# A change to a kernel

A Trainium2 kernel in raw Bass. Each change is traced through the code before it is run; then its result is given, and at the end why.

## The inputs

From the reference program:

~~~python
kernel_name = 'mk_conv_preact_d2_conv_nchw256_r4_b4fd0d'
~~~

The reference program's inputs, by name, type and shape:

~~~text
x: float32 [8, 64, 24, 24]
L0_conv_w_off: float32 [128, 64, 3, 3]
L0_conv_gamma: float32 [64]
L0_conv_beta: float32 [64]
L0_conv_w_pw: float32 [64, 64]
L1_conv_w1: float32 [8, 64]
L1_conv_b1: float32 [8]
L1_conv_w2: float32 [64, 8]
L1_conv_b2: float32 [64]
~~~

## The kernel

This version passes the check below. Parts that the changes do not touch are left out, as marked.

~~~python
import concourse.bass as bass
from concourse import mybir
from contextlib import ExitStack
def deform_conv_then_covariance_attention(nc, x, w_off, gamma, beta, w_pw, w1, b1, w2, b2, out):
    f32 = mybir.dt.float32
    i32 = mybir.dt.int32
    u32 = mybir.dt.uint32
    ALU = mybir.AluOpType
    ACT = mybir.ActivationFunctionType
    AXX = mybir.AxisListType.X
    MAX = bass.bass_isa.ReduceOp.max
    P = 128
    B, C, H, W = x.shape
    HID = w1.shape[0]
    T = B // 2
    PIX = H * W
    HH = H // 2
    Q = HH * W
    GR = W + 4
    GN = GR * GR
    GW = GR * (GR + 1)
    MR, MC = HH + 2, W + 2
# ... lines 23 to 31 stand in the diff
    TWO_BITS = 0x40000000
    STATS = 6
    x_pair = x.rearrange("(t par) c h w -> (par c) t (h w)", par=2)
    x_half = x.rearrange("b c (hh r) w -> hh c b (r w)", hh=2)
    out_half = out.rearrange("b c (hh r) w -> hh c b (r w)", hh=2)
    w_off_rows = w_off.rearrange("(c par) i kh kw -> par c (i kh kw)", par=2)
    ctx = ExitStack()
    with ctx:
        def sb(name, shape, dt=f32):
            return ctx.enter_context(nc.sbuf_tensor(name, shape, dt))
        def sem(name):
            return ctx.enter_context(nc.semaphore(name))
        xp_ = sb("x_pairs", [P, T, PIX])
        xh = sb("x_halves", [P, B, Q])
# ... lines 46 to 50 left out
        wpt = sb("w_pw_blocks", [P, P])
# ... lines 52 to 57 left out
        b2s = sb("b2_col", [P, 1])
        ident = sb("ident", [P, P])
# ... lines 60 to 69 stand in the diff
        eps = sb("eps", [P, 1])
        neg1 = sb("minus_one", [P, 1])
# ... lines 72 to 77 left out
        mv1 = sb("gn1_mean_var", [P, T, 2])
# ... lines 79 to 90 left out
        xd = sb("sampled", [P, B, Q])
# ... lines 92 to 118 left out
        mom = sb("bn_moments", [P, 2])
        g2 = sb("bn_channel", [P, 2])
# ... lines 121 to 135 stand in the diff
        S = sb("ns_s", [P, T, C])
        X = sb("ns_u_and_factor", [P, T, 1 + C])
        vv = sb("pooled", [P, 2, T])
        hd = sb("hidden", [HID, 2, T])
        att = sb("attention", [P, B])
        ar = sb("attention_rstd", [P, B])
        s1 = sb("out_scale", [P, B])
        c1 = sb("out_shift", [P, B])
        yo = sb("result", [P, B, Q])
        gmap_d = nc.dram_tensor("gmap_scratch", [B * C, GN], f32).ap()
        off_d = nc.dram_tensor("offset_scratch", [P * B * Q, 2], f32).ap()
        off_dv = off_d.rearrange("(p b q) k -> p b (q k)", p=P, b=B)
# ... lines 148 to 161 stand in the diff
        small_in = sem("small_inputs_in")
        wpn_zero = sem("w_pw_zeroed")
        pool_steps = sem("pool_steps")
        dve_steps = sem("dve_steps")
        act_steps = sem("act_steps")
# ... lines 167 to 171 left out
        wready = sem("weights_ready")
# ... lines 173 to 219 left out
        bn_mv = sem("bn_moments_ready")
        bn_ps = sem("bn_channel_in_psum")
# ... lines 222 to 244 stand in the diff
        q_ok = [sem(f"ns_factor_squared_ready_{k}") for k in range(2)]
        s_ps = sem("ns_next_s_in_psum")
# ... lines 247 to 253 left out
        out_scale_ok = sem("out_scale_ready")
# ... lines 255 to 257 left out
        class Steps:
            def __init__(self, eng, s, base=0, carrier=None):
                self.eng, self.s, self.base, self.n, self.carrier = eng, s, base, 0, carrier
            def then(self, ins):
                self.n = self.n + 1
                ins.then_inc(self.s, 1)
            def wait(self):
                self.eng.wait_ge(self.s, self.base + self.n)
                if self.carrier is not None:
                    self.eng.sem_inc(self.carrier, 1)
            def link(self, ins):
                self.then(ins)
                self.wait()
# ... lines 271 to 275 left out
        def windows(ap, n, step):
            return bass.AP(ap.tensor, ap.offset, [list(ap.ap[0]), [step, n]] + [list(d) for d in ap.ap[1:]])
        def a_level(g):
            t0, t1 = NS_HALF[g]
            return ps[:, Q_BANK[g], 0:(t1 - t0) * (1 + C)].rearrange("p (t c) -> p t c", c=1 + C)
        def b_level(g):
            t0, t1 = NS_HALF[g]
            return ps[:, S_BANK[g], 0:(t1 - t0) * (1 + C)].rearrange("p (t c) -> p t c", c=1 + C)
        def rows(ap):
            return ap.rearrange("p (r k) -> p r k", k=W)
# ... lines 286 to 291 stand in the diff
            sp.dma_start(xp_[:, 0, :], x_pair[:, 0, :]).then_inc(x_in[0], 16)
            sp.wait_ge(x_in[0], 16)
            for t in range(1, T):
                sp.dma_start(xp_[:, t, :], x_pair[:, t, :]).then_inc(x_in[t], 16)
            def copy_half_map(b):
                for hh in range(2):
# ... lines 298 to 317 left out
            for first, end in OUT_GROUPS:
# ... lines 319 to 321 left out
                for hh in range(2):
                    sp.dma_start(out_half[hh][:, first:end, :],
                                 yo[C * hh:C * hh + C, first:end, :]).then_inc(out_done, 16)
# ... lines 325 to 328 left out
        def _(pool):
            steps = Steps(pool, pool_steps)
            nc.gpsimd.memset(gmap[:, :, 0:2 * GR + 2], 0.0).then_inc(maps_zero, 1)
            nc.gpsimd.memset(gmap[:, :, (H + 1) * GR + 2:GW], 0.0).then_inc(maps_zero, 1)
            nc.gpsimd.memset(windows(gmap[:, :, 3 * GR - 2:3 * GR + 2], H - 1, GR), 0.0).then_inc(maps_zero, 1)
            whole = dict(allow_small_or_imprecise_dtypes=True)
            steps.link(nc.gpsimd.iota(iotaq[:], [[1, B * Q]], base=0, channel_multiplier=0, **whole))
            steps.link(nc.gpsimd.iota(iotag[:], [[1, W]], base=1, channel_multiplier=0, **whole))
            steps.link(nc.gpsimd.iota(f_row0[:], [[0, 1]], base=0, channel_multiplier=B * Q, **whole))
            steps.link(nc.gpsimd.iota(rowcol0[:, 1:2], [[0, 1]], base=1, channel_multiplier=0, **whole))
            for hh in range(2):
                half = slice(C * hh, C * hh + C)
# ... lines 341 to 346 stand in the diff
            for hh in range(2):
                half = slice(C * hh, C * hh + C)
                pool.dma_start(wpn[half, half], w_pw).then_inc(small_in, 16)
                pool.dma_start(w1n[:, hh, :], w1).then_inc(small_in, 16)
                pool.dma_start(w2n[half, :], w2).then_inc(small_in, 16)
                pool.dma_start(gb[half, 0:1], gamma.rearrange("(c k) -> c k", k=1)).then_inc(small_in, 16)
                pool.dma_start(gb[half, 1:2], beta.rearrange("(c k) -> c k", k=1)).then_inc(small_in, 16)
                pool.dma_start(b2s[half, :], b2.rearrange("(c k) -> c k", k=1)).then_inc(small_in, 16)
            pool.dma_start(b1s[:], b1.rearrange("(c k) -> c k", k=1)).then_inc(small_in, 16)
            pool.wait_ge(conv_ok, B - 1)
            for hh in range(2):
                pool.dma_start(xh[C * hh:C * hh + C], x_half[hh]).then_inc(xh_in, 16)
# ... lines 359 to 371 left out
            ch, at, q, row = (slp[:, j:j + 1] for j in range(4))
# ... lines 373 to 395 left out
        def _(act):
# ... lines 397 to 401 left out
            def normalised(b):
                t, src = b // 2, slice(C * (b % 2), C * (b % 2) + C)
# ... lines 404 to 443 left out
            nc.scalar.copy(wt[:, 3:6, :].rearrange("p a n -> p (a n)"), ps[:, 6, 0:3 * P]).then_inc(singles_ok, 1)
# ... lines 445 to 464 left out
            nc.scalar.activation(signs[:], excess[:], ACT.Sign, accum_out=counts[:, 0:1])
            act.wait_ge(wtrans, 3)
# ... lines 467 to 487 stand in the diff
            nc.scalar.activation(bnv[:, 0:1], bnv[:, 0:1], ACT.Sqrt, bias=eps[:], scale=-1.0).then_inc(bn_sd, 1)
            act.wait_ge(bn_ok, 1)
            for b in range(0, B, 2):
# ... lines 491 to 517 stand in the diff
            for k in range(ITERS - 1):
                act.wait_ge(q_ps, 2 * k + 2)
                nc.scalar.copy(X[:, T // 2:T], a_level(1)).then_inc(q_ok[1], 1)
                for g, (t0, t1) in enumerate(NS_HALF):
                    if k < ITERS - 2:
                        act.wait_ge(t_ok, 2 * k + g + 3)
# ... lines 524 to 529 stand in the diff
            act.wait_ge(att_ps, 1)
            nc.scalar.activation(att[:].rearrange("p (t par) -> p par t", par=2),
                                 pstat[:, 320:320 + B].rearrange("p (a n) -> p a n", a=2), ACT.Sigmoid,
                                 bias=b2s[:]).then_inc(att_ok, 1)
            act.wait_ge(out_scale_ok, 1)
            for b in range(OUT_SPLIT, B):
                nc.scalar.activation(yo[:, b, :], x1[:, b, :], ACT.Identity, bias=c1[:, b:b + 1],
                                     scale=s1[:, b:b + 1]).then_inc(yo_ok[1], 1)
        @block.tensor
        def _(pe):
            mm = nc.tensor.matmul
            def stay_busy(n, bank):
                for _ in range(n):
                    mm(ps[:, bank, 0:P], ident[:], ident[:], start=True, stop=True)
            def gn1_group(g, t0, t1):
# ... lines 545 to 547 left out
                mm(pstat[:, 2 * t0:2 * t0 + n], pairm[:], rhs, start=True, stop=True).then_inc(gn1_ps, 1)
# ... lines 549 to 559 left out
            for at, (first, second) in enumerate(((0, 3), (1, 4), (2, 5), (6, 6), (7, 7), (8, 8))):
                tap_to(lower, 5 + at // 3, at % 3, first)
                last = tap_to(upper, 5 + at // 3, at % 3, second)
                if at % 3 == 2:
                    last.then_inc(wtrans, 1)
            def conv(b, par, between=None):
# ... lines 566 to 571 left out
                def tile(par_out, chunk, rows, slot, first, start, stop):
                    out = slice(C * par_out, C * par_out + C)
                    at = first + 2 * GR * (NP * chunk + 1 - par_out)
# ... lines 575 to 583 left out
                for kx in range(3):
                    for par_out in range(2):
                        for chunk in range(2):
                            last = tile(par_out, chunk, slice(C * chunk, C * chunk + C), 3 + kx,
                                        (2 - chunk) * GR + kx + 2, start=False, stop=(kx == 2))
                last.then_inc(conv_ok, 1)
# ... lines 590 to 594 left out
            pe.wait_ge(small_in, 16 * 13)
# ... lines 596 to 603 stand in the diff
            last.then_inc(places_ps, 1)
            pe.wait_ge(wready, 1)
            pe.wait_ge(counts_ok, 1)
# ... lines 607 to 677 stand in the diff
                    for par in range(2):
                        h = slice(C * par, C * par + C)
# ... lines 680 to 692 stand in the diff
                    if k == 1:
                        pe.wait_ge(u_ok, g + 1)
                    products(g, a_level(g), factor, with_u).then_inc(q_ps, 1)
                for g in range(2):
                    pe.wait_ge(q_ok[g], k + 1)
                    if k:
                        pe.wait_ge(s_ok, 2 * k + g - 1)
# ... lines 700 to 706 stand in the diff
                    last = mm(pstat[h, 216 + t:217 + t], factor[h, t], X[h, t, 0:1], start=True, stop=True)
            last.then_inc(vec_ps, 1)
            pe.wait_ge(vec_ok, 1)
            mm(pstat[0:HID, 256:256 + B], w1t[:], vv[:].rearrange("p a n -> p (a n)"), start=True,
# ... lines 711 to 715 left out
        def _(dve):
            v = nc.vector
            steps = Steps(dve, dve_steps)
            link, then, wait = steps.link, steps.then, steps.wait
            v.memset(ones[:], 1.0).then_inc(ones_ok, 1)
            for j in range(32):
                last = v.memset(lane[:, j:j + 1], float(j))
# ... lines 723 to 725 left out
            wait()
            link(v.transpose(lanet[:], lane[:]))
            for q in range(0, P, 32):
                blk = slice(q, q + 32)
                last = v.tensor_tensor(ident[blk, blk], lane[blk], lanet[blk], ALU.is_equal)
            last.then_inc(consts, 1)
# ... lines 732 to 737 left out
            def over(m, k):
                g = m[:].rearrange("p (g k) -> p g k", k=k)
# ... lines 740 to 756 stand in the diff
                    for k in range(2):
                        then(v.bn_stats(st1[:, t, k, :], xp_[:, t, Q * k:Q * k + Q]))
                wait()
                for t in range(t0, t1):
                    last = v.bn_aggr(mv1[:, t, :], st1[:, t].rearrange("p a n -> p (a n)"))
                last.then_inc(gn1_mv, 1)
            def gn1_scale(g, t0, t1):
# ... lines 764 to 768 left out
                v.scalar_tensor_tensor(v1[:, t0:t1], view[:, :, 1], 0.5, dev, ALU.mult, ALU.add).then_inc(gn1_v, 1)
# ... lines 770 to 777 left out
            v.tensor_scalar(interior(0, C, 1, 2), xp_[0:C, 0, :].rearrange("p (r k) -> p r k", k=W), r1[0:C, 0:1],
                            nb1[0:C, 0:1], ALU.mult, ALU.add).then_inc(first_shift_ok, 1)
            dve.wait_ge(wtrans, 1)
            v.tensor_copy(wt[:, 0:3, :].rearrange("p a n -> p (a n)"), ps[:, 5, 0:3 * P]).then_inc(pairs_ok, 1)
            later_constants()
            gn1_mean_var(1, T)
            def differences(b, par):
                dve.wait_ge(half_map_in[b], 32)
                v.tensor_tensor(dx[:, par], hmap[:, b, :, 1:MC], hmap[:, b, :, 0:MC - 1],
                                ALU.subtract).then_inc(dx_ok, 1)
            def image_step(b, par, ahead=True, current=True, before=True, between=None):
# ... lines 789 to 812 left out
                if current:
# ... lines 814 to 820 left out
                    v.tensor_tensor(h[:, 0:2], h[:, 0:2], windows(off[:, b, :, 1], 2, 0), ALU.mult).then_inc(along, 1)
                if before:
                    dve.wait_ge(across, 2 * b)
                    v.tensor_tensor(xd[:, b - 1], vd[:], g[:, 1], ALU.add).then_inc(image_done, 1)
                if current:
                    dve.wait_ge(along, 4 * b + 2)
                    v.tensor_tensor(rows(h[:, 1]), rows(h[:, 1]), hmap[:, b, 1:1 + HH, 1:1 + W],
                                    ALU.add).then_inc(along, 1)
                    dve.wait_ge(chosen, 2 * b + 2)
                    v.tensor_tensor(h[:, 0], h[:, 0], mrow[:, par], ALU.add).then_inc(along, 1)
# ... lines 831 to 835 left out
            def locate_slot():
# ... lines 837 to 845 left out
                then(v.tensor_scalar(chans, chans, float(C * (B - 1)), None, ALU.min))
                link(v.tensor_scalar(place, place, float(Q - 1), None, ALU.min))
                v.scalar_tensor_tensor(gidx[:, 1:2], in_seven, chans, chan[:], ALU.max, ALU.add).then_inc(rows_ok, 1)
                then(v.tensor_scalar(at_seven, code, float(B * Q - 1), None, ALU.min))
                link(v.scalar_tensor_tensor(at_first, chans, float(Q) / C, place, ALU.mult, ALU.add))
# ... lines 851 to 859 stand in the diff
            image_step(B - 1, 1, ahead=False, between=locate_slot)
# ... lines 861 to 868 left out
            at, row, col, img, rr = (sl[:, j:j + 1] for j in range(5))
            def find_slot(steps):
                link, then = steps.link, steps.then
# ... lines 872 to 876 left out
                v.scalar_tensor_tensor(gidx[:, 1:2], img, float(C), chan[:], ALU.mult, ALU.add).then_inc(rows_ok, 1)
# ... lines 878 to 881 left out
            def sample_slot(n, steps):
# ... lines 883 to 886 left out
                for k in range(2):
                    last = v.tensor_scalar(tent[:, k, :], iotag[:], slr[:, k:k + 1], None, ALU.subtract)
# ... lines 889 to 894 left out
                link(v.tensor_tensor(inner, inner, tent[:, 1:2, :].broadcast_to([P, H, W]), ALU.mult))
                link(v.reduce_sum(slrow[:], inner, AXX))
                link(v.scalar_tensor_tensor(spare[:, 0:W], slrow[:], 1.0, tent[:, 0, :], ALU.mult, ALU.mult,
# ... lines 898 to 903 stand in the diff
                first = Steps(dve, after_steps)
# ... lines 905 to 909 left out
                v.reduce_sum(count[:], yof, AXX).then_inc(count_ok, 1)
# ... lines 911 to 931 left out
            link, then, wait = late.link, late.then, late.wait
# ... lines 933 to 941 left out
            v.tensor_tensor(mom[:, 0:1], mom[:, 0:1], slval[:], ALU.add)
            v.scalar_tensor_tensor(mom[:, 1:2], slval[:], slval[:], mom[:, 1:2], ALU.mult, ALU.add).then_inc(bn_mv, 1)
            def put_slot(b0, b1):
                v.copy_predicated(xd[:, b0:b1].rearrange("p b q -> p (b q)"),
                                  mask[:, b0:b1].rearrange("p b q -> p (b q)").bitcast(i32),
# ... lines 947 to 953 stand in the diff
            dve.wait_ge(bn_sd, 1)
            link(v.reciprocal(bnv[:, 1:2], bnv[:, 0:1]))
            link(v.tensor_tensor(bnv[:, 1:2], bnv[:, 1:2], gb[:, 0:1], ALU.mult))
# ... lines 957 to 1025 stand in the diff
                t0, t1 = NS_HALF[0]
                dve.wait_ge(q_ps, 2 * k + 1)
                v.tensor_copy(X[:, t0:t1], a_level(0)).then_inc(q_ok[0], 1)
                for g, (t0, t1) in enumerate(NS_HALF):
                    dve.wait_ge(s_ps, 2 * k + g + 1)
                    v.scalar_tensor_tensor(X[:, t0:t1, 1:1 + C], b_level(g)[:, :, 1:1 + C], -0.5,
                                           windows(id15[:], t1 - t0, 0), ALU.mult, ALU.add).then_inc(t_ok, 1)
                    if k == 0:
                        v.tensor_copy(X[:, t0:t1, 0], b_level(g)[:, :, 0]).then_inc(u_ok, 1)
            dve.wait_ge(vec_ps, 1)
            dve.wait_ge(sn_ok, 1)
            for par in range(2):
                h = slice(C * par, C * par + C)
# ... lines 1039 to 1049 stand in the diff
                                ALU.add).then_inc(yo_ok[0], 1)
_INS = ['x', 'L0_conv_w_off', 'L0_conv_gamma', 'L0_conv_beta', 'L0_conv_w_pw',
# ... lines 1052 to 1070 left out
~~~

## The check

Each version is built for the chip and then run in the instruction-level simulator with its race detector on. The run must end, and the outputs must be finite and agree with the reference within bounds. A version can fail by a data race, a semaphore race, a deadlock, NaN or inf, wrong values, a read of memory that it has not written, or a refusal by the build. The simulator fills memory that was never written with NaN and refuses most reads of bytes that still belong to an earlier tile.

## Change 1, to the kernel above

~~~diff
--- before.py
+++ after.py
@@ -23,9 +23,9 @@
     NP = HH // 2
     BANK = 512
     TP = Q // 3
+    CHUNKS = 3 * B
     MAGIC = 1.5 * 2.0 ** 23
     ITERS = 5
-    G2 = B // 2
     OUT_GROUPS = ((0, 3), (3, B))
     OUT_SPLIT = 5
     EPS = 1e-5
@@ -60,10 +60,9 @@
         lane = sb("lane", [P, 32])
         lanet = sb("lane_of_partition", [P, 32])
         pairm = sb("sum_of_group_pair", [P, P])
-        halfm = sb("mean_of_halves", [P, P])
-        halfd = sb("deviation_from_halves", [P, P])
-        quadm = sb("mean_of_group_halves", [P, P])
-        quadd = sb("deviation_from_group_halves", [P, P])
+        halfs = sb("sum_of_halves", [P, P])
+        blockones = sb("ones_per_image", [P, P])
+        wst = sb("w_pw_stacked", [P, C])
         ones = sb("ones", [P, P])
         id64 = sb("ident_per_image", [P, C])
         id15 = sb("ident_times_1_5", [P, C])
@@ -121,15 +120,21 @@
         bnv = sb("bn_scalars", [P, 4])
         xr = sb("relu_out", [P, B, Q])
         x1 = sb("x1", [P, B, Q])
-        st3 = sb("gn2_stats", [P, B, 6])
-        mv3 = sb("gn2_mean_var", [P, B, 2])
-        g3 = sb("gn2_group", [P, 3, B, 2])
-        q3 = sb("gn2_second_moment", [P, B])
-        r3 = sb("gn2_rstd", [P, B])
-        nc3 = sb("gn2_center", [P, B])
-        xn = sb("centered", [P, B, Q])
-        xt = sb("centered_t", [TP, T, 3, 2, 2, C])
-        dg = sb("second_moment_share", [P, B])
+        xmean = sb("minus_x_mean", [P, B])
+        xt = sb("x1_t", [TP, CHUNKS, P])
+        rsum = sb("relu_sums", [P, B])
+        srn = sb("sum_rows", [B, C])
+        sapart = sb("sum_rows_apart", [B, B, C])
+        mc = sb("x1_mean", [P, T])
+        dev2 = sb("mean_deviation_squared", [P, T])
+        dprod = sb("diagonal_products", [P, T, C])
+        dsum = sb("second_moments", [P, T])
+        q3 = sb("gn2_moment", [P, T])
+        v3 = sb("gn2_var", [P, T])
+        sd3 = sb("gn2_std", [P, T])
+        rhs3 = sb("rstd_diagonals_and_shares", [P, T * C + T])
+        vals = sb("rstd_and_mean_offset", [P, 2, T])
+        nat = sb("rstd_and_mean_offset_per_half", [P, 2, B])
         tr = sb("trace", [P, T])
         rtr = sb("one_over_trace", [P, T])
         snorm = sb("sqrt_norm", [P, T])
@@ -148,14 +153,15 @@
         ps = ctx.enter_context(nc.psum_tensor("ps", [P, 8, BANK], f32))
         pstat = ps[:, 4, :]
         NS_HALF = ((0, T // 2), (T // 2, T))
-        Q_BANK, S_BANK = (0, 3), (1, 2)
-        X1_BANK = (0, 1, 2, 3, 5, 6, 7, 0)
-        X1_ACT = (0, 4, 5, 6)
-        COV_BANK = (7, 3)
-        pcov = [ps[:, bank, 0:T // 2 * P].rearrange("p (t c) -> p t c", c=P) for bank in COV_BANK]
+        Q_BANK, S_BANK = (2, 3), (6, 7)
+        XT_BANK = (0, 1, 2, 3, 5, 6)
+        XT_ACT = (1, 3, 5)
+        NAT_GROUPS = ((0, 5), (5, 10), (10, 15), (15, 18), (18, 21), (21, 24))
+        NAT_BANK = (5, 0, 1, 5, 0, 1)
+        pcov = ps[:, 7, 0:T * C].rearrange("p (t c) -> p t c", c=C)
+        prow = ps[:, 3, 0:T * C].rearrange("p (t c) -> p t c", c=C)
+        ptrace = ps[:, 3, T * C:T * C + T]
         places = pstat[:, 224:224 + Q]
-        var3 = pstat[:, 128:128 + B]
-        stat3 = pstat[:, 64:64 + 6 * B].rearrange("p (m b k) -> p m b k", m=3, b=B)
         x_in = [sem(f"x_tile_in_{t}") for t in range(T)]
         xh_in = sem("x_halves_in")
         w_in = sem("w_off_in")
@@ -222,23 +228,31 @@
         bn_v = sem("bn_var_ready")
         bn_sd = sem("bn_std_ready")
         bn_ok = sem("bn_scale_ready")
+        halfs_ok = sem("sum_of_halves_ready")
+        mean_ps = sem("x_mean_in_psum")
+        xc_ok = sem("x_centered")
         xr_ok = sem("relu_out_ready")
-        pw_ok = sem("pointwise_in_psum")
-        x1_stats_ok = sem("x1_statistics_taken")
-        x1_early = sem("x1_copied_by_act")
-        x1_late = sem("x1_copied_by_dve")
-        gn2_mv = sem("gn2_mean_var_ready")
-        gn2_ps = sem("gn2_group_in_psum")
-        gn2_q = sem("gn2_second_moment_ready")
+        wst_ok = sem("w_pw_stacked_ready")
+        pw_ok = sem("x1_t_in_psum")
+        xt_act = sem("x1_t_copied_by_act")
+        xt_dve = sem("x1_t_copied_by_dve")
+        rs_ok = sem("relu_sums_ready")
+        sums_ps = sem("x1_sums_in_psum")
+        apart_ok = sem("sum_rows_apart_ready")
+        mc_ok = sem("x1_mean_ready")
+        gm_ps = sem("group_mean_in_psum")
+        dev_ok = sem("mean_deviation_ready")
+        cov_ps = sem("cov_in_psum")
+        gn2_q = sem("gn2_moment_ready")
         gn2_vps = sem("gn2_var_in_psum")
         gn2_sd = sem("gn2_std_ready")
-        xn_ok = sem("centered_ready")
-        xt_ps = sem("centered_t_in_psum")
-        xt_ok = sem("centered_t_ready")
-        cov_ps = sem("cov_in_psum")
-        dg_ok = sem("second_moment_shares_ready")
+        rhs3_ok = sem("rstd_diagonals_ready")
+        row_ps = sem("rstd_rows_in_psum")
         rtr_ok = sem("traces_ready")
-        tr_ps = sem("trace_in_psum")
+        nat_ps = sem("x1_in_psum")
+        nat_ok = sem("x1_ready")
+        vals_ps = sem("rstd_per_half_in_psum")
+        vals_ok = sem("rstd_per_half_ready")
         sn_ok = sem("sqrt_norm_ready")
         t_ok = sem("ns_factor_ready")
         q_ps = sem("ns_factor_squared_in_psum")
@@ -286,6 +300,11 @@
         def rows3(ap):
             return ap.rearrange("p d (r k) -> p d r k", k=W)
         chans, place, in_seven, at_seven, at_first, code = (found[:, j:j + 1] for j in range(6))
+        xhf, xrf, x1f = (ap[:].rearrange("p b q -> p (b q)") for ap in (xh, xr, x1))
+        def x_chunk(n):
+            return ps[0:TP, XT_BANK[n // 4], P * (n % 4):P * (n % 4) + P]
+        def xt_group(g):
+            return xt[:, 4 * g:4 * g + 4, :].rearrange("p n c -> p (n c)"), ps[0:TP, XT_BANK[g], 0:4 * P]
         block = ctx.enter_context(nc.Block())
         @block.sync
         def _(sp):
@@ -341,6 +360,9 @@
                 steps.link(nc.gpsimd.iota(chan[half], [[0, 1]], base=0, channel_multiplier=1, **whole))
                 steps.link(nc.gpsimd.iota(rowcol0[half, 0:1], [[0, 1]], base=1 + HH * hh, channel_multiplier=0,
                                           **whole))
+            steps.link(nc.gpsimd.memset(blockones[:], 0.0))
+            for par in range(2):
+                steps.link(nc.gpsimd.memset(blockones[C * par:C * par + C, C * par:C * par + C], 1.0))
             steps.link(nc.gpsimd.iota(weight64[:], [[C, B]], base=0, channel_multiplier=0, **whole))
             pool.sem_inc(positions_ok, 1)
             pool.wait_ge(wpn_zero, 1)
@@ -467,21 +489,33 @@
             nc.scalar.copy(wpt[:], ps[:, 7, 0:P])
             nc.scalar.copy(w1t[:], ps[:, 7, P:P + HID])
             nc.scalar.copy(w2t[:], ps[0:HID, 7, 2 * P:3 * P]).then_inc(wready, 1)
+            act.wait_ge(mean_ps, 2)
+            nc.scalar.activation(xmean[:].rearrange("p (t par) -> p par t", par=2),
+                                 ps[:, 5, 0:B].rearrange("p (par t) -> p par t", par=2), ACT.Identity,
+                                 scale=-1.0).then_inc(act_steps, 1)
+            act.wait_ge(act_steps, 1)
+            act.wait_ge(xh_in, 32)
+            def center_x(b):
+                nc.scalar.activation(xh[:, b], xh[:, b], ACT.Identity, bias=xmean[:, b:b + 1]).then_inc(xc_ok, 1)
+            for b in range(4):
+                center_x(b)
             act.wait_ge(places_ps, 1)
             act.wait_ge(rows_ok, 1)
             nc.scalar.activation(xr[:, 0], places, ACT.Sign, accum_out=counts[:, 1:2])
             nc.scalar.activation(xr[:, 1], mask[:, B - 1], ACT.Sign, accum_out=counts[:, 2:3]).then_inc(counts_ok, 1)
             def sum_of_squares(g, b0, b1):
                 act.wait_ge(zeroed, g + 1)
-                nc.scalar.activation(xn[:, b0:b1], xd[:, b0:b1], ACT.Square,
+                nc.scalar.activation(x1[:, b0:b1], xd[:, b0:b1], ACT.Square,
                                      accum_out=sums[:, g, 1:2]).then_inc(sums_ok, 1)
             sum_of_squares(0, 0, STATS)
+            for b in range(4, B):
+                center_x(b)
             act.wait_ge(positions_ok, 1)
             act.wait_ge(slot_rc_ok, 1)
             for k in range(2):
                 last = nc.scalar.activation(stent[:, k], iotag[:], ACT.Abs, bias=slrc[:, k:k + 1], scale=-1.0)
             last.then_inc(act_steps, 1)
-            act.wait_ge(act_steps, 1)
+            act.wait_ge(act_steps, 2)
             nc.scalar.activation(stent[:], stent[:], ACT.Relu, bias=1.0, scale=-1.0).then_inc(tents_ok, 1)
             sum_of_squares(1, STATS, B)
             act.wait_ge(bn_v, 1)
@@ -491,27 +525,17 @@
                 act.wait_ge(slot_put, b // 2 + 2)
                 nc.scalar.activation(xr[:, b:b + 2, :], xd[:, b:b + 2, :], ACT.Relu, bias=bnv[:, 3:4],
                                      scale=bnv[:, 1:2]).then_inc(xr_ok, 1)
-            def copy_x1(b):
-                act.wait_ge(x1_stats_ok, b + 1)
-                nc.scalar.copy(x1[:, b], ps[:, X1_BANK[b], 0:Q]).then_inc(x1_early, 1)
-            def gn2_std(g):
-                half = slice(G2 * g, G2 * g + G2)
-                act.wait_ge(gn2_vps, g + 1)
-                nc.scalar.activation(q3[:, half], var3[:, half], ACT.Sqrt, bias=eps[:]).then_inc(gn2_sd, 1)
-            def copy_transposed(b):
-                act.wait_ge(xt_ps, b + 1)
-                nc.scalar.copy(xt[:, b // 2, :, :, b % 2, :].rearrange("p a h c -> p (a h) c"),
-                               ps[0:TP, 5 + b % 2, 0:3 * P].rearrange("p (a c) -> p a c", c=C)).then_inc(xt_ok, 1)
-            for b in X1_ACT[:2]:
-                copy_x1(b)
-            gn2_std(0)
-            for b in X1_ACT[2:]:
-                copy_x1(b)
-            for b in range(G2):
-                copy_transposed(b)
-            gn2_std(1)
-            for b in range(G2, B):
-                copy_transposed(b)
+            for g in XT_ACT:
+                act.wait_ge(pw_ok, g + 1)
+                nc.scalar.copy(*xt_group(g)).then_inc(xt_act, 1)
+            def copy_natural(j):
+                n0, n1 = NAT_GROUPS[j]
+                act.wait_ge(nat_ps, j + 1)
+                nc.scalar.copy(x1f[:, TP * n0:TP * n1], ps[:, NAT_BANK[j], 0:TP * (n1 - n0)]).then_inc(nat_ok, 1)
+            act.wait_ge(gn2_vps, 1)
+            nc.scalar.activation(sd3[:], pstat[:, 48:48 + T], ACT.Sqrt, bias=eps[:], scale=0.5).then_inc(gn2_sd, 1)
+            for j in range(3):
+                copy_natural(j)
             act.wait_ge(rtr_ok, 1)
             nc.scalar.activation(snorm[:], tr[:], ACT.Sqrt, scale=1.0 / PIX).then_inc(sn_ok, 1)
             nc.scalar.preload_act_table(ACT.Sigmoid)
@@ -524,6 +548,13 @@
                         if k == 0:
                             act.wait_ge(u_ok, g + 1)
                         nc.scalar.copy(S[:, t0:t1], b_level(g)[:, :, 1:1 + C]).then_inc(s_ok, 1)
+                if k < 3:
+                    copy_natural(3 + k)
+                if k == 2:
+                    act.wait_ge(vals_ps, 2)
+                    nc.scalar.copy(nat[:].rearrange("p k (t par) -> p par k t", par=2),
+                                   pstat[:, 128:128 + 2 * B].rearrange("p (par k t) -> p par k t", par=2,
+                                                                       k=2)).then_inc(vals_ok, 1)
             act.wait_ge(hid_ps, 1)
             nc.scalar.activation(hd[:], pstat[0:HID, 256:256 + B].rearrange("p (a n) -> p a n", a=2), ACT.Relu,
                                  bias=b1s[:]).then_inc(hid_ok, 1)
@@ -596,8 +627,22 @@
             nc.tensor.transpose(ps[:, 7, 0:P], wpn[:], ident[:])
             nc.tensor.transpose(ps[:, 7, P:P + HID], w1n[:].rearrange("p a n -> p (a n)"), ident[0:HID, 0:HID])
             nc.tensor.transpose(ps[0:HID, 7, 2 * P:3 * P], w2n[:], ident[:]).then_inc(wtrans, 1)
-            def start_x1(b):
-                mm(ps[:, X1_BANK[b], 0:Q], ident[:], xh[:, b, :], start=True, stop=False)
+            pe.wait_ge(halfs_ok, 1)
+            for par in range(2):
+                h = slice(C * par, C * par + C)
+                if par:
+                    pe.wait_ge(mean_ps, par)
+                mm(ps[:, 5, T * par:T * par + T], halfs[h, :], mv1[h, :, 0], start=True,
+                   stop=True).then_inc(mean_ps, 1)
+            def start_chunk(n):
+                pe.wait_ge(xc_ok, n // 3 + 1)
+                mm(x_chunk(n), xhf[:, TP * n:TP * n + TP], ident[:], start=(n % 4 == 0), stop=False)
+            def finish_group(g):
+                for n in range(4 * g, 4 * g + 4):
+                    pe.wait_ge(xr_ok, n // 6 + 1)
+                    last = mm(x_chunk(n), xrf[:, TP * n:TP * n + TP], wpt[:], start=False, stop=(n % 4 == 3))
+                last.then_inc(pw_ok, 1)
+            pe.wait_ge(mean_ps, 2)
             for b in range(B - 1):
                 pe.wait_ge(mask_ok, b + 1)
                 last = mm(places, ident[:], mask[:, b, :], start=(b == 0), stop=(b == B - 2))
@@ -607,71 +652,65 @@
             for k in range(3):
                 last = mm(ps[0:1, 7, 0:P], counts[:, k:k + 1], ident[:], start=(k == 0), stop=(k == 2))
             last.then_inc(counts_ps, 1)
-            pe.wait_ge(xh_in, 32)
             pe.wait_ge(off_ok, B)
-            for b in range(B - 2):
-                start_x1(b)
+            for n in range(12):
+                start_chunk(n)
             pe.wait_ge(most_ok, 1)
             pe.wait_ge(slot_off_in, 16)
-            stay_busy(10, 7)
+            for n in range(12, CHUNKS):
+                start_chunk(n)
             pe.wait_ge(bn_mv, 1)
-            mm(pstat[:, 32:34], halfm[:], mom[:], start=True, stop=True).then_inc(bn_ps, 1)
-            stay_busy(10, 7)
-            start_x1(B - 2)
-            def pointwise(b):
-                pe.wait_ge(xr_ok, b // 2 + 1)
-                mm(ps[:, X1_BANK[b], 0:Q], wpt[:], xr[:, b, :], start=False, stop=True).then_inc(pw_ok, 1)
-            def gn2_group(g):
-                pe.wait_ge(gn2_mv, g + 1)
-                rhs = mv3[:, G2 * g:G2 * g + G2, :].rearrange("p b k -> p (b k)")
-                for k, mat in enumerate((quadm, quadd, halfm)):
-                    at = 64 + 2 * B * k + 2 * G2 * g
-                    last = mm(pstat[:, at:at + 2 * G2], mat[:], rhs, start=True, stop=True)
-                last.then_inc(gn2_ps, 1)
-            def gn2_var(g):
-                pe.wait_ge(gn2_q, g + 1)
-                half = slice(G2 * g, G2 * g + G2)
-                mm(var3[:, half], quadm[:], q3[:, half], start=True, stop=True).then_inc(gn2_vps, 1)
-            def transposes(b):
-                pe.wait_ge(xn_ok, b + 1)
-                if b >= 2:
-                    pe.wait_ge(xt_ok, b - 1)
-                else:
-                    pe.wait_ge(x1_early, X1_ACT.index(X1_BANK.index(5 + b)) + 1)
-                for k in range(3):
-                    last = nc.tensor.transpose(ps[0:TP, 5 + b % 2, P * k:P * k + P],
-                                               xn[:, b, TP * k:TP * k + TP], ident[:])
-                last.then_inc(xt_ps, 1)
+            mm(pstat[:, 32:34], halfs[:], mom[:], start=True, stop=True).then_inc(bn_ps, 1)
+            stay_busy(6, 7)
             def covariance(t):
-                pe.wait_ge(xt_ok, 2 * t + 2)
-                if t == T // 2:
-                    pe.wait_ge(x1_late, X1_BANK.index(COV_BANK[1]))
-                if t == 0:
-                    pe.wait_ge(x1_early, X1_ACT.index(X1_BANK.index(7)) + 1)
+                group = (6 * t + 5) // 4
+                pe.wait_ge(xt_act, sum(g <= group for g in XT_ACT))
+                pe.wait_ge(xt_dve, sum(g <= group for g in range(len(XT_BANK)) if g not in XT_ACT))
                 for k in range(3):
                     for hh in range(2):
-                        m = xt[:, t, k, hh].rearrange("p a c -> p (a c)")
-                        last = mm(pcov[t // (T // 2)][:, t % (T // 2)], m, m, start=(k == 0 and hh == 0), stop=(k == 2 and hh == 1))
-                last.then_inc(cov_ps, 1)
-            for b in range(G2 + 2):
-                pointwise(b)
-            gn2_group(0)
-            pointwise(B - 2)
-            gn2_var(0)
-            pe.wait_ge(x1_early, 1)
-            start_x1(B - 1)
-            pointwise(B - 1)
-            pe.wait_ge(x1_early, 2)
-            stay_busy(5, 5)
-            pe.wait_ge(gn2_sd, 1)
-            gn2_group(1)
-            for b in range(G2):
-                transposes(b)
-            pe.wait_ge(x1_early, len(X1_ACT))
-            stay_busy(2, 7)
-            gn2_var(1)
+                        for par in range(2):
+                            m = xt[:, 6 * t + 3 * par + k, C * hh:C * hh + C]
+                            mm(pcov[C * par:C * par + C, t], m, m, start=(t == 0 and k == 0 and hh == 0), stop=False)
+            def remove_means(t):
+                pe.wait_ge(apart_ok, 1)
+                for par in range(2):
+                    last = mm(pcov[C * par:C * par + C, t], sapart[:, 2 * t + par], srn[:], start=False, stop=(t == T - 1))
+                return last
+            def natural(j):
+                if j >= 3:
+                    pe.wait_ge(nat_ok, j - 2)
+                n0, n1 = NAT_GROUPS[j]
+                for n in range(n0, n1):
+                    last = nc.tensor.transpose(ps[:, NAT_BANK[j], TP * (n - n0):TP * (n - n0) + TP], xt[:, n],
+                                               ident[0:TP, 0:TP])
+                last.then_inc(nat_ps, 1)
+            for g in range(3):
+                finish_group(g)
             covariance(0)
+            finish_group(3)
+            finish_group(4)
             covariance(1)
+            finish_group(5)
+            covariance(2)
+            pe.wait_ge(wst_ok, 1)
+            pe.wait_ge(rs_ok, T)
+            mm(pstat[0:B, 64:64 + C], rsum[:], wst[:], start=True, stop=True)
+            for par in range(2):
+                last = mm(pstat[C * par:C * par + C, 52:52 + T], wst[:], rsum[:, par:B:2], start=True, stop=True)
+            last.then_inc(sums_ps, 1)
+            covariance(3)
+            pe.wait_ge(mc_ok, 1)
+            mm(pstat[:, 56:56 + T], pairm[:], mc[:], start=True, stop=True).then_inc(gm_ps, 1)
+            for t in range(T):
+                last = remove_means(t)
+            last.then_inc(cov_ps, 1)
+            natural(0)
+            pe.wait_ge(gn2_q, 1)
+            mm(pstat[:, 48:48 + T], pairm[:], q3[:], start=True, stop=True).then_inc(gn2_vps, 1)
+            natural(1)
+            pe.wait_ge(rhs3_ok, 1)
+            mm(ps[:, 3, 0:T * C + T], blockones[:], rhs3[:], start=True, stop=True).then_inc(row_ps, 1)
+            natural(2)
             def products(g, out, left, right):
                 t0, t1 = NS_HALF[g]
                 for t in range(t0, t1):
@@ -680,13 +719,6 @@
                         last = mm(out[h, t - t0], left[h, t], right[h, t], start=True, stop=True)
                 return last
             factor, square, with_u = X[:, :, 1:1 + C], X[:, :, 1:1 + C], X[:]
-            for b in range(G2, B):
-                transposes(b)
-            pe.wait_ge(dg_ok, 1)
-            mm(pstat[:, 192:192 + B], ones[:], dg[:], start=True, stop=True).then_inc(tr_ps, 1)
-            covariance(T - 2)
-            covariance(T - 1)
-            pe.wait_ge(x1_late, G2)
             for k in range(ITERS - 1):
                 for g in range(2):
                     pe.wait_ge(t_ok, 2 * k + g + 1)
@@ -700,7 +732,16 @@
                         products(g, b_level(g)[:, :, 1:1 + C], S, square).then_inc(s_ps, 1)
                     else:
                         products(g, b_level(g), S, with_u).then_inc(s_ps, 1)
+                if k < 3:
+                    natural(3 + k)
+                if k < 2:
+                    h = slice(C * k, C * k + C)
+                    if k:
+                        pe.wait_ge(vals_ps, k)
+                    mm(pstat[:, 128 + B * k:128 + B * k + B], halfs[h, :], vals[h].rearrange("p k t -> p (k t)"),
+                       start=True, stop=True).then_inc(vals_ps, 1)
             pe.wait_ge(t_ok, 2 * ITERS)
+            pe.wait_ge(vals_ok, 1)
             for t in range(T):
                 for par in range(2):
                     h = slice(C * par, C * par + C)
@@ -740,17 +781,15 @@
                 return [g[:, :, j:j + 1].broadcast_to([P, P // k, k]) for j in range(k)]
             dve.wait_ge(consts, 1)
             v.tensor_tensor(pairm[:].rearrange("p (g k) -> p g k", k=2), *over(ident, 2), ALU.add).then_inc(mats, 1)
-            def late_constants():
+            def sum_of_halves():
                 idh = ident[:].rearrange("p (h c) -> p h c", h=2)
                 h0, h1 = (idh[:, j:j + 1, :].broadcast_to([P, 2, C]) for j in range(2))
-                then(v.tensor_tensor(halfm[:].rearrange("p (h c) -> p h c", h=2), h0, h1, ALU.add))
+                v.tensor_tensor(halfs[:].rearrange("p (h c) -> p h c", h=2), h0, h1, ALU.add).then_inc(halfs_ok, 1)
+            def late_constants():
                 link(v.tensor_tensor(id64[:], ident[:, 0:C], ident[:, C:P], ALU.add))
-                link(v.tensor_tensor(quadm[:].rearrange("p (g k) -> p g k", k=2), *over(halfm, 2), ALU.add))
-                then(v.tensor_scalar(halfm[:], halfm[:], 0.5, None, ALU.mult))
                 then(v.tensor_scalar(id15[:], id64[:], 1.5, None, ALU.mult))
-                link(v.tensor_scalar(quadm[:], quadm[:], 0.25, None, ALU.mult))
-                v.tensor_tensor(halfd[:], ident[:], halfm[:], ALU.subtract)
-                then(v.tensor_tensor(quadd[:], ident[:], quadm[:], ALU.subtract))
+                dve.wait_ge(wready, 1)
+                v.tensor_tensor(wst[:], wpt[:, 0:C], wpt[:, C:P], ALU.add).then_inc(wst_ok, 1)
             def gn1_mean_var(t0, t1):
                 for t in range(t0, t1):
                     dve.wait_ge(x_in[t], 16)
@@ -851,9 +890,9 @@
                 v.scalar_tensor_tensor(gidx[:, 0:1], at_seven, at_first, f_row0[:], ALU.max, ALU.add).then_inc(rows_ok, 1)
                 zero_far(0, 0, STATS)
             differences(0, 0)
+            sum_of_halves()
             gn1_scale(2, 1, T)
             differences(1, 1)
-            late_constants()
             image_step(0, 0, ahead=False, before=False)
             for b in range(1, B - 1):
                 image_step(b, b % 2)
@@ -898,6 +937,7 @@
                                             accum_out=slval[:]))
             dve.wait_ge(counts_ps, 1)
             v.reduce_max(most[:], ps[0:1, 7, 0:P], AXX).then_inc(most_ok, 1)
+            late_constants()
             dve.wait_ge(most_ok, 1)
             more = v.value_load(most[0:1, :].bitcast(i32))
             with v.If(more > TWO_BITS):
@@ -947,7 +987,7 @@
                                   slval[:].broadcast_to([P, (b1 - b0) * Q])).then_inc(slot_put, 1)
             put_slot(0, 1)
             dve.wait_ge(bn_ps, 1)
-            link(v.tensor_scalar(g2[:], pstat[:, 32:34], -1.0 / (B * Q), None, ALU.mult))
+            link(v.tensor_scalar(g2[:], pstat[:, 32:34], -0.5 / (B * Q), None, ALU.mult))
             v.scalar_tensor_tensor(bnv[:, 0:1], g2[:, 0:1], g2[:, 0:1], g2[:, 1:2], ALU.mult,
                                    ALU.add).then_inc(bn_v, 1)
             put_slot(1, 2)
@@ -957,69 +997,51 @@
             v.scalar_tensor_tensor(bnv[:, 3:4], g2[:, 0:1], bnv[:, 1:2], gb[:, 1:2], ALU.mult, ALU.add).then_inc(bn_ok, 1)
             for b in range(2, B, 2):
                 put_slot(b, b + 2)
-            def x1_stats(b):
-                dve.wait_ge(pw_ok, b + 1)
-                v.bn_stats(st3[:, b, :], ps[:, X1_BANK[b], 0:Q]).then_inc(x1_stats_ok, 1)
-            def gn2_mean_var(g):
-                dve.wait_ge(x1_stats_ok, G2 * g + G2)
-                for b in range(G2 * g, G2 * g + G2):
-                    last = v.bn_aggr(mv3[:, b], st3[:, b])
-                last.then_inc(gn2_mv, 1)
-            def gn2_second(g):
-                half = slice(G2 * g, G2 * g + G2)
-                dve.wait_ge(gn2_ps, g + 1)
-                link(v.tensor_copy(g3[:, :, half, :], stat3[:, :, half, :]))
-                link(v.tensor_tensor(q3[:, half], g3[:, 1, half, 0], g3[:, 1, half, 0], ALU.mult))
-                v.tensor_tensor(q3[:, half], q3[:, half], mv3[:, half, 1], ALU.add).then_inc(gn2_q, 1)
-            def center(g):
-                half = slice(G2 * g, G2 * g + G2)
-                dve.wait_ge(gn2_sd, g + 1)
-                link(v.reciprocal(r3[:, half], q3[:, half]))
-                link(v.scalar_tensor_tensor(nc3[:, half], g3[:, 2, half, 0], -1.0, r3[:, half], ALU.mult, ALU.mult))
-                for b in range(G2 * g, G2 * g + G2):
-                    if b in X1_ACT:
-                        dve.wait_ge(x1_early, X1_ACT.index(b) + 1)
-                        src = x1[:, b]
-                    else:
-                        src = ps[:, X1_BANK[b], 0:Q]
-                    v.tensor_scalar(xn[:, b], src, r3[:, b:b + 1], nc3[:, b:b + 1], ALU.mult,
-                                    ALU.add).then_inc(xn_ok, 1)
-            def copy_x1(b):
-                v.tensor_copy(x1[:, b], ps[:, X1_BANK[b], 0:Q]).then_inc(x1_late, 1)
-            for b in range(G2):
-                x1_stats(b)
-            gn2_mean_var(0)
-            x1_stats(G2)
-            gn2_second(0)
-            x1_stats(G2 + 1)
-            x1_stats(G2 + 2)
-            x1_stats(G2 + 3)
-            gn2_mean_var(1)
-            center(0)
-            gn2_second(1)
-            for b in range(1, G2):
-                copy_x1(b)
-            center(1)
-            copy_x1(B - 1)
-            link(v.tensor_tensor(dg[:], mv3[:, :, 0], g3[:, 2, :, 0], ALU.subtract))
-            link(v.tensor_tensor(dg[:], dg[:], dg[:], ALU.mult))
-            link(v.tensor_tensor(dg[:], dg[:], mv3[:, :, 1], ALU.add))
-            link(v.tensor_tensor(dg[:], dg[:], r3[:], ALU.mult))
-            v.tensor_tensor(dg[:], dg[:], r3[:], ALU.mult).then_inc(dg_ok, 1)
-            dve.wait_ge(tr_ps, 1)
-            for par in range(2):
-                h = slice(C * par, C * par + C)
-                trace = pstat[h, 192:192 + B].rearrange("p (t a) -> p a t", a=2)[:, par]
-                link(v.tensor_scalar(tr[h], trace, float(Q), None, ALU.mult))
-            v.reciprocal(rtr[:], tr[:]).then_inc(rtr_ok, 1)
-            dve.wait_ge(rtr_ok, 1)
-            for g, (t0, t1) in enumerate(NS_HALF):
-                dve.wait_ge(cov_ps, t1)
-                for par in range(2):
-                    h = slice(C * par, C * par + C)
-                    last = v.tensor_tensor(S[h, t0:t1], pcov[g][h, :, h],
-                                           rtr[h, t0:t1].unsqueeze(2).broadcast_to([C, t1 - t0, C]), ALU.mult)
-                link(last)
+            def copy_group(g):
+                dve.wait_ge(pw_ok, g + 1)
+                v.tensor_copy(*xt_group(g)).then_inc(xt_dve, 1)
+            def relu_sums(j):
+                dve.wait_ge(xr_ok, j + 1)
+                v.reduce_sum(rsum[:, 2 * j:2 * j + 2], xr[:, 2 * j:2 * j + 2], AXX).then_inc(rs_ok, 1)
+            copy_group(0)
+            relu_sums(0)
+            relu_sums(1)
+            copy_group(2)
+            relu_sums(2)
+            copy_group(4)
+            relu_sums(3)
+            dve.wait_ge(sums_ps, 1)
+            srow = pstat[0:B, 64:64 + C]
+            v.tensor_scalar(srn[:], srow, -1.0 / PIX, None, ALU.mult)
+            v.tensor_tensor(sapart[:], windows(srow, B, 0), ident[0:B, 0:B].unsqueeze(2).broadcast_to([B, B, C]),
+                            ALU.mult).then_inc(apart_ok, 1)
+            link(v.scalar_tensor_tensor(mc[:], pstat[:, 52:52 + T], 1.0 / PIX, mv1[:, :, 0], ALU.mult, ALU.add))
+            dve.sem_inc(mc_ok, 1)
+            dve.wait_ge(gm_ps, 1)
+            gm2 = pstat[:, 56:56 + T]
+            then(v.scalar_tensor_tensor(vals[:, 1], gm2, -0.5, mv1[:, :, 0], ALU.mult, ALU.add))
+            link(v.scalar_tensor_tensor(mc[:], gm2, -0.5, mc[:], ALU.mult, ALU.add))
+            then(v.tensor_tensor(dev2[:], mc[:], mc[:], ALU.mult))
+            dve.wait_ge(cov_ps, 1)
+            link(v.tensor_tensor(dprod[:], pcov, windows(id64[:], T, 0), ALU.mult))
+            link(v.reduce_sum(dsum[:], dprod[:], AXX))
+            v.scalar_tensor_tensor(q3[:], dsum[:], 1.0 / PIX, dev2[:], ALU.mult, ALU.add).then_inc(gn2_q, 1)
+            dve.wait_ge(gn2_vps, 1)
+            dve.wait_ge(gn2_sd, 1)
+            link(v.reciprocal(vals[:, 0], sd3[:]))
+            then(v.tensor_tensor(rhs3[:, 0:T * C].rearrange("p (t c) -> p t c", c=C), windows(id64[:], T, 0),
+                                 vals[:, 0].unsqueeze(2).broadcast_to([P, T, C]), ALU.mult))
+            link(v.tensor_tensor(v3[:], vals[:, 0], vals[:, 0], ALU.mult))
+            v.tensor_tensor(rhs3[:, T * C:T * C + T], dsum[:], v3[:], ALU.mult).then_inc(rhs3_ok, 1)
+            then(v.tensor_tensor(dprod[:], pcov, vals[:, 0].unsqueeze(2).broadcast_to([P, T, C]), ALU.mult))
+            dve.wait_ge(row_ps, 1)
+            then(v.reciprocal(rtr[:], ptrace))
+            v.tensor_copy(tr[:], ptrace).then_inc(rtr_ok, 1)
+            wait()
+            for t0, t1 in NS_HALF:
+                for t in range(t0, t1):
+                    then(v.scalar_tensor_tensor(S[:, t], dprod[:, t], rtr[:, t:t + 1], prow[:, t], ALU.mult, ALU.mult))
+                wait()
                 v.scalar_tensor_tensor(X[:, t0:t1, 1:1 + C], S[:, t0:t1], -0.5, windows(id15[:], t1 - t0, 0), ALU.mult,
                                        ALU.add).then_inc(t_ok, 1)
             for k in range(ITERS - 1):
@@ -1039,11 +1061,14 @@
                 last = v.scalar_tensor_tensor(vv[h, par, :], pstat[h, 216:216 + T], 1.0 / C, snorm[h], ALU.mult,
                                               ALU.mult)
             last.then_inc(vec_ok, 1)
-            dve.wait_ge(x1_early, len(X1_ACT))
+            dve.wait_ge(nat_ok, len(NAT_GROUPS))
+            dve.wait_ge(vals_ok, 1)
             dve.wait_ge(att_ok, 1)
-            link(v.tensor_tensor(ar[:], att[:], r3[:], ALU.mult))
+            link(v.tensor_tensor(ar[:], att[:], nat[:, 0], ALU.mult))
+            then(v.tensor_tensor(c1[:], ar[:], nat[:, 1], ALU.mult))
             v.tensor_scalar(s1[:], ar[:], 1.0, None, ALU.add)
-            v.scalar_tensor_tensor(c1[:], g3[:, 0, :, 0], -1.0, ar[:], ALU.mult, ALU.mult).then_inc(out_scale_ok, 1)
+            wait()
+            v.tensor_tensor(c1[:], c1[:], xmean[:], ALU.subtract).then_inc(out_scale_ok, 1)
             dve.wait_ge(out_scale_ok, 1)
             for b in range(OUT_SPLIT):
                 v.tensor_scalar(yo[:, b], x1[:, b], s1[:, b:b + 1], c1[:, b:b + 1], ALU.mult,
~~~

### Trace

**1. The hunks in order.**
- Constants: `CHUNKS = 3 * B` is added and `G2` goes.
- SBUF: `halfm/halfd/quadm/quadd` become `halfs`, `blockones`, `wst`. The `st3 … dg` set becomes `xmean`, a new `xt`, `rsum`, `srn`, `sapart`, `mc`, `rhs3`, `vals`, `nat` and others.
- PSUM: `Q_BANK`, `S_BANK`, `XT_BANK`, `NAT_BANK`, `pcov` (bank 7), `prow` and `ptrace` (bank 3).
- Semaphores are swapped. Helpers `x_chunk` and `xt_group` are added.
- Pool: three memsets on `blockones`.
- ACT: `xmean`, in-place centering of `xh`, scratch moved to `x1`, then `xt` copies, `sd3`, `copy_natural` and `nat`.
- PE: mean matmuls, transposed pointwise, covariance, mean removal, natural transposes, `vals`.
- DVE: constants moved, BN scale -0.5, new statistics, S start and output scale.

**2. Sizes.** `places = pstat[:, 224:224 + Q]` gives Q at most 288, and a 24 by 24 image fits: Q=288, TP=96. A natural group is 5*96=480 columns of 512, the rstd row 4*64+4=260, `pcov` 256, an `xt` group 4*128=512. All fit one bank. New `xt` is 24*128*4=12288 B per partition, as before, and `xn` is gone, so space falls. About eight semaphores are added net.

**3. Means.** `halfs[k,m]` is 1 where k and m agree mod 64. `mm(ps[:, 5, T * par:...], halfs[h, :], mv1[h, :, 0])` puts the mean of image 2t+par in both halves. Could the two row tiles (partitions 0 and 64) collide in bank 5? `if par: pe.wait_ge(mean_ps, par)` separates them, and `pe.wait_ge(mean_ps, 2)` closes the second. Earlier bank 5 content was read by the DVE `pairs_ok` copy, which precedes `halfs_ok` on the DVE queue. The conv banks are in omitted lines, so bank 5 against a late conv reader cannot be settled from print.

**4. Centering.** The `xmean` activation increments `act_steps`, and ACT waits for 1 before using it as bias. The later tent wait was raised to 2. `xh_in` 32 is waited. `start_chunk(n)` waits `xc_ok >= n//3+1`: n=0 needs 1, n=11 needs 4, n=23 needs 8. The first four centerings come before ACT's `places_ps` wait, the rest after `sum_of_squares(0)`, whose `zeroed` 1 comes from DVE before `most_ok`. Is there a cycle? PE reaches `places` without `xc_ok`, and chunks 12 to 23 need nothing that DVE would take from PE later. No cycle.

**5. Accumulation flags.** Four chunks share a bank, with `start=(n % 4 == 0)`. The first clears bits over the bank's quadrants 0 to 2, and the other three overwrite where bits are clear, as the Trainium skill's PSUM page describes. `finish_group` adds with `start=False`. Its wait `xr_ok >= n//6+1` is one per image pair: n=5 gives 1, n=6 gives 2, n=23 gives 4. `pcov` clears once per `par` half at t=0, and later t land on cleared columns. This holds too.

**6. Copies and covariance.** `group=(6t+5)//4` is 1, 2, 4, 5. ACT counts needed are 1, 1, 2, 3 and DVE counts 1, 2, 3, 3. ACT copies 1, 3, 5 and DVE 0, 2, 4, in that order. Chunk index `6t+3par+k` equals 3b+k. PE before covariance(0) needs only groups 0 to 2 finished. DVE's `copy_group(4)` needs `pw_ok` 5, which follows covariance(0) alone. No cycle.

**7. Sums.** `wst` adds the two diagonal blocks of `wpt`, after `wready`. ACT signals `wready` before `counts_ok`, hence before `counts_ps`, so DVE's wait is met. `srow` is the pixel sum of the pointwise part, and the centered x sums to zero. `sapart` is `srow` on the diagonal image, so `remove_means` subtracts S S^T/PIX, with `srn` covered by the same `apart_ok`. The operand `rsum[:, par:B:2]` is a stepped slice, legal as a free-dimension step. That its slicing syntax is accepted is not shown in print.

**8. Bank 4 traffic.** After `sums_ps`, PE next writes bank 4 only after `mc_ok`, which follows both DVE reads through `link`. After `gm_ps` it waits `gn2_q`, which follows the `gm2` reads. ACT's square-root read precedes `gn2_sd`, which DVE waits on before `rhs3_ok`, and PE's `vals` matmuls come after `t_ok`. The two `vals` matmuls are separated by `pe.wait_ge(vals_ps, k)`. The vector products wait `vals_ok`. Nothing collides.

**9. DVE statistics.** Each read after write: `mc` by link, `dev2` by the next link, `dsum` by link, `v3` by link, and both parts of `rhs3` before `rhs3_ok`. `dprod` and `rtr` are covered by `wait()` before S. No instruction takes two PSUM inputs: `dprod` with `prow`, `pcov` with `id64`, `gm2` with `mv1`. `id64` and `id15` were written in `late_constants`, whose later `wst_ok` PE consumes before `sums_ps`.

**10. Formulae.** Pair sum with scale 0.5 in `sd3` gives the group variance from second moment plus squared deviation. `prow` gives the column rstd and `ptrace` the trace, so S is r_i cov r_j / trace, and `snorm` is sqrt(tr/PIX) as before. BN: `halfs` doubles the old `halfm`, and -0.5 replaces -1. The output: y = x1c*s1 + ar*(m-g) + m, which `c1 = ar*nat1 - xmean` gives.

**11. Iterations.** Banks are 2, 3, 6, 7 for the products and 5, 0, 1 for `natural`. `natural(0)` reuses bank 5 after `xt_dve` 3. `natural(3)` waits `nat_ok` 1, (4) waits 2, (5) waits 3. Bank 3's `prow` is read before the second `t_ok`, on which PE's bank 3 product waits. Bank 7's `pcov` is read before that as well. ACT's `copy_natural(3+k)` needs `nat_ps` 4+k, issued by PE at the end of iteration k and waiting only on copies made before the loop. `vals_ps` 2 is reached at k=1, and ACT asks at k=2.

**12. Remaining accesses.** `blockones` is written by Pool before `positions_ok`; ACT waits on that before the tents, which lead on to `bn_mv` and PE. The scratch writes to `x1` and the later natural copies are all ACT, with `bn_v` between. DVE reads `x1` after `nat_ok` 6. Removed semaphores have no visible leftover waits. Omitted lines that might name `xn` or `halfm` cannot be ruled on.

**13. Weighing.** No fault follows from the printed lines. The riskiest new access is the mean matmul into bank 5 ahead of `off_ok`; against the visible earlier reader it is closed by `pe.wait_ge(halfs_ok, 1)`. The forecast is a pass, with the remaining risk in bank 5 and the omitted lines.

Verdict before the run: it passes the check (chance of passing: 80 in 100).

### Result

The version passed the check.

## Why change 1 passed

A near version failed with a data race:

~~~text
PsumBankConflict: PSUM bank conflict (core 0): PE WRITE(ps) and the earlier DVE READ(ps) both use PSUM bank 3, partitions 0-31, and nothing orders them: the earlier instruction is DVE instruction #219 and engine PE is only synchronized with DVE instructions through #218.
Prior Instruction I-1560 : DVE TensorCopy out=[dt.float32@trace_set:[[4, 128], [1, 4]]] in=[dt.float32@ps_set+1792:[[4096, 128], [1, 4]]]  update:S[traces_ready]++1
[cut]
~~~

From that version to this one:

~~~diff
--- before.py
+++ after.py
@@ -1036,5 +1036,7 @@
             then(v.tensor_tensor(dprod[:], pcov, vals[:, 0].unsqueeze(2).broadcast_to([P, T, C]), ALU.mult))
             dve.wait_ge(row_ps, 1)
-            link(v.reciprocal(rtr[:], ptrace))
+            then(v.reciprocal(rtr[:], ptrace))
+            v.tensor_copy(tr[:], ptrace).then_inc(rtr_ok, 1)
+            wait()
             for t0, t1 in NS_HALF:
                 for t in range(t0, t1):
@@ -1043,5 +1045,4 @@
                 v.scalar_tensor_tensor(X[:, t0:t1, 1:1 + C], S[:, t0:t1], -0.5, windows(id15[:], t1 - t0, 0), ALU.mult,
                                        ALU.add).then_inc(t_ok, 1)
-            v.tensor_copy(tr[:], ptrace).then_inc(rtr_ok, 1)
             for k in range(ITERS - 1):
                 t0, t1 = NS_HALF[0]
~~~

The easy place to break is PSUM bank 3, which holds `prow` and `ptrace` and then becomes `a_level(1)`, since `Q_BANK` is `(2, 3)`. At k=0 PE's second group waits only for `t_ok` 2 before `products(g, a_level(g), factor, with_u)` writes that bank. So every DVE read of bank 3 must precede the DVE instruction giving `t_ok` 2.

Here `v.reciprocal(rtr[:], ptrace)`, `v.tensor_copy(tr[:], ptrace).then_inc(rtr_ok, 1)` and the `prow[:, t]` products all stand before it. DVE is strict FIFO, as the PSUM page of the Trainium skill states, so that increment follows them.

The near version put the `tr` copy after the loop that increments `t_ok`. Its message fits: the read is at `ps_set+1792`, and 3*512+256 = 1792 is `ptrace`. PE is synchronized through DVE #218, likely the `X` write with the second `t_ok`, while the copy is #219. The PE write is cut from the message; likely it is that first group-1 product.

The message gives the bank-conflict rule, and the same skill page says two engines on one bank and quadrant at once raise `PSUM_COLLISION`, so the near version would be a hazard on a chip too (not run).

The trace in hindsight. The forecast was right. Step 11 decided it, with "Bank 3's prow is read before the second t_ok", but it left out the two `ptrace` reads in that bank, including the `tr` copy that broke the near version. Step 13 instead ranked the bank 5 mean matmul as riskiest.

Step 8 is false in "both DVE reads": three DVE instructions read bank 4 there, into `srn`, `sapart` and `mc`; the order claimed holds. Step 7 is inexact in "adds the two diagonal blocks": the sum is of the column halves `wpt[:, 0:C]` and `wpt[:, C:P]`, which stacks the two blocks on their own partitions.

Step 3's doubt about conv readers of bank 5 and step 12's doubt about left-out names rested on unprinted lines. The pass settles them for the simulator, as it does step 7's doubt over `rsum[:, par:B:2]`; none was run on a chip.

To carry over. When a PSUM bank holding a small result is reused for later matmuls, list every reader of that bank, scalar columns such as `ptrace` included, and check that each precedes the increment the next TensorE write waits on.
